# A change to a kernel

A Trainium2 kernel in Tile for eight cores. Each change is traced through the code before it is run; then its result is given, and at the end why.

## The inputs

From the reference program:

~~~python
kernel_name = 'mk_flamingo_gated_d1_seqx_r4_21e41c'
~~~

The reference program's inputs, by name, type and shape, before any split over the cores:

~~~text
x: bfloat16 [8, 256, 512]
ctx_2048: bfloat16 [8, 256, 512]
g_xattn: bfloat16 [1]
g_ffn: bfloat16 [1]
L0_ffn_norm_w: bfloat16 [512]
L0_ffn_gate_w: bfloat16 [16, 512]
L0_ffn_gate_b: bfloat16 [16]
L0_ffn_w1: bfloat16 [16, 1024, 512]
L0_ffn_b1: bfloat16 [16, 1024]
L0_ffn_w2: bfloat16 [16, 512, 512]
L0_ffn_b2: bfloat16 [16, 512]
~~~

## The kernel

This version passes the check below.

~~~python
from concourse import bass, mybir
from concourse.libnrt import PhysicalAddress, get_dma_mask_from_physical, logical_to_physical_core_id
BF = mybir.dt.bfloat16
F32 = mybir.dt.float32
I32 = mybir.dt.int32
U32 = mybir.dt.uint32
ALU = mybir.AluOpType
ACT = mybir.ActivationFunctionType
AX = mybir.AxisListType
GROUP = [list(range(8))]
SILU_CAP = 11.914 / (1.0 + 2.718281828459045 ** -11.914)
def input_shard_spec():
    e8 = ("core_a", "core_b", "hbm")
    return {
        "x": (e8, None, None),
        "ctx_2048": (e8, None, None),
        "L0_ffn_w1": (e8, None, None),
        "L0_ffn_b1": (e8, None),
        "L0_ffn_w2": (e8, None, None),
    }
def kernel(tc, ins, outs):
    nc = tc.nc
    x, ctx = ins["x"], ins["ctx_2048"]
    w1, w2, b1, b2 = ins["L0_ffn_w1"], ins["L0_ffn_w2"], ins["L0_ffn_b1"], ins["L0_ffn_b2"]
    out = outs[0]
    NT = 1024
    DUMP = 512
    t_all = nc.dram_tensor("t_all", [2 * NT, 512], BF)
    dacc = [nc.dram_tensor(f"dacc{b}", [NT + DUMP, 512], BF) for b in range(2)]
    PE = mybir.EngineType.PE
    SYNC = mybir.DependencyInfo(mybir.DependencyClass.Sync, mybir.DependencyReason.DATA)
    NOSYNC = mybir.DependencyInfo(mybir.DependencyClass.NoSync, mybir.DependencyReason.DATA)
    with (
        tc.sbuf_pool(name="const", bufs=1) as cp,
        tc.sbuf_pool(name="work", bufs=2) as wp,
        tc.sbuf_pool(name="wstage", bufs=1) as wsp,
        tc.sbuf_pool(name="moe", bufs=2) as mp,
        tc.psum_pool(name="psmm", bufs=1) as pmm,
    ):
        x_sb = cp.tile([128, 2, 512], BF, name="x_sb")
        c_sb = cp.tile([128, 2, 512], BF, name="c_sb")
        for b in range(2):
            nc.sync.dma_start(out=x_sb[:, b], in_=x[0].rearrange("(p b) f -> p b f", b=2)[:, b])
        nc.scalar.dma_start(out=c_sb[:], in_=ctx[0].rearrange("(p b) f -> p b f", b=2))
        gx = cp.tile([128, 2], BF, name="gx")
        nw4 = cp.tile([4, 128], BF, name="nw4")
        gw = cp.tile([16, 512], BF, name="gw")
        gb = cp.tile([1, 16], BF, name="gb")
        b1r = cp.tile([8, 256], BF, name="b1r")
        b2s = cp.tile([16, 512], BF, name="b2s")
        w1s = wsp.tile([128, 2, 4, 1024], BF, name="w1s")
        w2s = wsp.tile([128, 2, 4, 512], BF, name="w2s")
        nc.scalar.dma_start(out=gx[:, 0:1], in_=ins["g_xattn"][:].unsqueeze(0).to_broadcast([128, 1]))
        nc.scalar.dma_start(out=gx[:, 1:2], in_=ins["g_ffn"][:].unsqueeze(0).to_broadcast([128, 1]))
        nc.sync.dma_start(out=nw4[:], in_=ins["L0_ffn_norm_w"][:].rearrange("(k p) -> k p", p=128))
        nc.sync.dma_start(out=gw[:], in_=ins["L0_ffn_gate_w"][:, :])
        nc.sync.dma_start(out=gb[:], in_=ins["L0_ffn_gate_b"][:].unsqueeze(0))
        nc.sync.dma_start(out=b1r[:], in_=b1[:, :].rearrange("e (c q) -> (e c) q", q=256))
        def load_w1(e, c0, c1):
            return nc.sync.dma_start(out=w1s[:, e, c0:c1], in_=w1[e].rearrange("(c p t) h -> p c (t h)", p=128, t=2)[:, c0:c1])
        def load_w2(e):
            return nc.sync.dma_start(out=w2s[:, e], in_=w2[e].rearrange("(q p) i -> p q i", p=128))
        load_w1(0, 0, 4)
        load_w2(0)
        load_w1(1, 0, 4)
        nc.sync.dma_start(out=b2s[:], in_=b2[:, :])
        NB = 6
        banks = [pmm.tile([128, 512], F32, name=f"mm{i}") for i in range(8)]
        mms, trs = banks[:NB], banks[NB:]
        turn = [0, 0]
        warm = cp.tile([128, 512], BF, name="warm")
        nc.vector.memset(warm[:], 0.5)
        for i in range(8):
            nc.tensor.matmul(banks[i][:], lhsT=warm[:, 0:128], rhs=warm[:], start=True, stop=True)
        def keep_warm(n, data, behind=None):
            bank = next_mm()
            for _ in range(n):
                i = nc.tensor.matmul(bank, lhsT=data[:, 0:128], rhs=data, start=True, stop=True)
                if behind is not None:
                    tc.add_manual_dep(i.ins, behind.ins.name, NOSYNC, reason="order")
        def next_mm():
            turn[0] += 1
            return mms[turn[0] % NB][:]
        def next_tr():
            turn[1] += 1
            return trs[turn[1] % 2][:]
        def next_bf():
            return next_mm().bitcast(BF)
        onesb = cp.tile([128, 128], BF, name="onesb")
        nc.vector.memset(onesb[:], 1.0)
        mhalf = cp.tile([128, 4], F32, name="mhalf")
        nc.vector.memset(mhalf[:], -0.5)
        ident = cp.tile([128, 128], BF, name="ident")
        tri = cp.tile([128, 128], BF, name="tri")
        nc.gpsimd.affine_select(out=ident[:], in_=onesb[:], pattern=[[-1, 128]], compare_op=ALU.is_equal, fill=0.0, base=0, channel_multiplier=1)
        MAGIC = 12582912.0
        tilef = cp.tile([128, 128], BF, name="tilef")
        nc.vector.memset(tilef[:], 1.0 / 128)
        trif = cp.tile([128, 128], BF, name="trif")
        nc.gpsimd.affine_select(out=trif[:], in_=tilef[:], pattern=[[1, 128]], compare_op=ALU.is_gt, fill=0.0, base=0, channel_multiplier=-1)
        tr_ = nc.vector.scalar_tensor_tensor(out=tri[:], in0=ident[:], scalar=64.5 / 128, in1=trif[:], op0=ALU.mult, op1=ALU.add)
        iotf = cp.tile([128, 128], F32, name="iotf")
        nc.gpsimd.iota(iotf[:], pattern=[[1, 128]], base=0, channel_multiplier=0, allow_small_or_imprecise_dtypes=True)
        iota = cp.tile([128, 128], BF, name="iota")
        io_ = nc.vector.tensor_scalar(out=iota[:], in0=iotf[:], scalar1=-1.0 / 128, scalar2=63.5 / 128, op0=ALU.mult, op1=ALU.add)
        hio = cp.tile([128, 8], F32, name="hio")
        nc.gpsimd.iota(hio[:], pattern=[[1, 8]], base=-4095, channel_multiplier=0, allow_small_or_imprecise_dtypes=True)
        hi_ = nc.vector.tensor_scalar(out=hio[:], in0=hio[:], scalar1=MAGIC, scalar2=None, op0=ALU.add)
        vals = cp.tile([128, 2, 2, 8, 3], BF, name="vals")
        for b in range(2):
            nc.gpsimd.iota(vals[:, b, :, :, 0], pattern=[[0, 2], [128, 8]], base=b * NT, channel_multiplier=0, allow_small_or_imprecise_dtypes=True)
            nc.gpsimd.iota(vals[:, b, :, :, 2], pattern=[[0, 2], [0, 8]], base=0, channel_multiplier=1, allow_small_or_imprecise_dtypes=True)
        dump = cp.tile([128, 2, 4], F32, name="dump")
        nc.gpsimd.iota(dump[:], pattern=[[0, 2], [128, 4]], base=NT, channel_multiplier=1, allow_small_or_imprecise_dtypes=True)
        thr = cp.tile([1, 4, 4], F32, name="thr")
        nc.gpsimd.iota(thr[:], pattern=[[0, 4], [128, 4]], base=0, channel_multiplier=0, allow_small_or_imprecise_dtypes=True)
        zero = cp.tile([128, 512], BF, name="zero")
        nc.gpsimd.memset(zero[:], 0.0)
        def order(inst, *befores):
            for o in befores:
                tc.add_manual_dep(inst.ins, o.ins.name, NOSYNC, reason="order")
            return inst
        def clear(b, row, rows, behind):
            zd = nc.sync.dma_start(out=dacc[b][row : row + rows, :].rearrange("(p a) f -> p a f", p=128), in_=zero[:].unsqueeze(1).to_broadcast([128, rows // 128, 512]))
            tc.add_manual_dep(zd.ins, behind.ins.name, SYNC, reason="clear later")
        junk = cp.tile([128, 16], BF, name="junk")
        nc.scalar.activation(out=junk[:], in_=onesb[:, 0:16], func=ACT.Tanh)
        th = cp.tile([128, 2], F32, name="th")
        nc.scalar.activation(out=th[:], in_=gx[:], func=ACT.Tanh)
        thh = cp.tile([128, 1], F32, name="thh")
        nc.scalar.activation(out=thh[:], in_=th[:, 0:1], func=ACT.Copy, scale=0.5)
        st = wp.tile([128, 2, 6], F32, name="stx")
        mvx = wp.tile([128, 2, 2], F32, name="mvx")
        rsx = wp.tile([128, 2], F32, name="rsx")
        vex = wp.tile([128, 2], F32, name="vex")
        q_sb = cp.tile([128, 2, 512], BF, name="q_sb")
        for b in range(2):
            order(nc.vector.bn_stats(out=st[:, b], in_=x_sb[:, b]), *(before if b else (hi_, io_, tr_)))
            nc.vector.bn_aggr(out=mvx[:, b], in_=st[:, b])
            before = (nc.vector.tensor_scalar(out=vex[:, b : b + 1], in0=mvx[:, b, 1:2], scalar1=1e-5, scalar2=None, op0=ALU.add),)
            pw_ = nc.gpsimd.tensor_tensor(out=rsx[:, b : b + 1], in0=vex[:, b : b + 1], in1=mhalf[:, 0:1], op=ALU.pow)
            nc.vector.tensor_scalar(out=q_sb[:, b], in0=x_sb[:, b], scalar1=mvx[:, b, 0:1], scalar2=rsx[:, b : b + 1], op0=ALU.subtract, op1=ALU.mult)
        vt = cp.tile([128, 4, 256], BF, name="vt")
        pvt = next_bf()
        for i in range(4):
            for b in range(2):
                nc.tensor.transpose(pvt[:, i * 256 + b * 128 : i * 256 + b * 128 + 128], c_sb[:, b, i * 128 : i * 128 + 128], ident[:])
        nc.scalar.activation(out=vt[:].rearrange("p a b -> p (a b)"), in_=pvt, func=ACT.Copy, scale=thh[:, 0:1])
        s_sb = cp.tile([128, 4, 512], BF, name="s_sb")
        pss = [next_mm() for i in range(4)]
        for b in range(2):
            for i in range(4):
                qk = nc.tensor.matmul(pss[i], lhsT=q_sb[:, b, i * 128 : i * 128 + 128], rhs=c_sb[:, b], start=b == 0, stop=b == 1)
        for i in range(4):
            tanh = nc.scalar.activation(out=s_sb[:, i], in_=pss[i], func=ACT.Tanh, scale=1.0 / 32.0)
        psmall = next_bf()
        nc.tensor.transpose(psmall[:, 0:4], nw4[:], ident[0:4, 0:4])
        for k in range(4):
            nc.tensor.transpose(psmall[:, 16 + k * 16 : 32 + k * 16], gw[:, k * 128 : k * 128 + 128], ident[0:16, 0:16])
        for tt in range(2):
            nc.tensor.transpose(psmall[:, 96 + tt * 8 : 104 + tt * 8], b1r[:].rearrange("q (p t) -> q t p", t=2)[:, tt], ident[0:8, 0:8])
        nw = cp.tile([128, 4], F32, name="nw")
        order(nc.scalar.activation(out=nw[:], in_=psmall[:, 0:4], func=ACT.Copy), tanh)
        gwt = cp.tile([128, 4, 16], BF, name="gwt")
        for k in range(4):
            nc.scalar.activation(out=gwt[:, k], in_=psmall[:, 16 + k * 16 : 32 + k * 16], func=ACT.Copy, scale=nw[:, k : k + 1])
        b1a = cp.tile([128, 8], F32, name="b1a")
        b1b = cp.tile([128, 8], F32, name="b1b")
        order(nc.scalar.activation(out=b1a[:], in_=psmall[:, 96:104], func=ACT.Copy, scale=1.702), tanh)
        order(nc.scalar.activation(out=b1b[:], in_=psmall[:, 104:112], func=ACT.Copy, bias=1.0), tanh)
        x1 = cp.tile([128, 2, 512], F32, name="x1")
        st1 = wp.tile([128, 2, 6], F32, name="st1")
        mv1 = wp.tile([128, 2, 2], F32, name="mv1")
        vv = wp.tile([128, 2, 2], F32, name="vv")
        rr = wp.tile([128, 2, 2], F32, name="rr")
        t_sb = cp.tile([128, 2, 512], BF, name="t_sb")
        svt = cp.tile([128, 2], F32, name="svt")
        mean1 = cp.tile([128, 2], F32, name="mean1")
        pos_ = []
        for b in range(2):
            po = next_mm()
            order(nc.tensor.matmul(po, lhsT=ident[:], rhs=x_sb[:, b], start=True, stop=False), qk)
            for i in range(4):
                pv = nc.tensor.matmul(po, lhsT=vt[:, i, b * 128 : b * 128 + 128], rhs=s_sb[:, i], start=False, stop=i == 3)
                if b == 1 and i > 0:
                    order(pv, pv0)
            pv0 = pv
            pos_.append(po)
        def normalize(b, stats_after=(), t_after=()):
            order(nc.vector.bn_stats(out=st1[:, b], in_=pos_[b]), *stats_after)
            nc.vector.bn_aggr(out=mv1[:, b], in_=st1[:, b])
            vi = nc.vector.tensor_scalar(out=vv[:, b, 0:1], in0=mv1[:, b, 1:2], scalar1=1.0 + 1e-5, scalar2=1e-10, op0=ALU.mult, op1=ALU.add)
            nc.gpsimd.tensor_tensor(out=rr[:, b, 0:1], in0=vv[:, b, 0:1], in1=mhalf[:, 0:1], op=ALU.pow)
            ti = order(nc.vector.tensor_scalar(out=t_sb[:, b], in0=pos_[b], scalar1=mv1[:, b, 0:1], scalar2=rr[:, b, 0:1], op0=ALU.subtract, op1=ALU.mult), *t_after)
            return vi, ti
        gall = [cp.tile([16, 128], BF, name=f"gall{b}") for b in range(2)]
        gt = [cp.tile([16, 128], BF, name=f"gt{b}") for b in range(2)]
        CW = 256
        delta = [[cp.tile([128, 8, CW], BF, name=f"delta{b}{w}") for w in range(2)] for b in range(2)]
        oall = [[cp.tile([128, 8, CW], BF, name=f"oall{b}{w}") for w in range(2)] for b in range(2)]
        base = cp.tile([128, 2, 512], F32, name="base")
        fin = cp.tile([128, 2, 512], BF, name="fin")
        with tc.collective(
            replica_groups=GROUP, sems=12,
            shared_outs=[t_all[0:NT, :], t_all[NT:, :], gall[0][:], gall[1][:], *[t[:] for g in (delta, oall) for h in g for t in h]],
        ) as cc:
            tt_sb = cp.tile([128, 2, 4, 128], BF, name="tt_sb")
            lg = cp.tile([128, 2, 24], F32, name="lg")
            NEG = -3.0e38
            nc.vector.memset(lg[:], NEG)
            g16 = cp.tile([128, 2, 16], BF, name="g16")
            gsum = wp.tile([128, 2], F32, name="gsum")
            grec = wp.tile([128, 2], F32, name="grec")
            v8 = wp.tile([128, 2, 8], F32, name="v8")
            nv = wp.tile([128, 2], F32, name="nv")
            rp = wp.tile([128, 2, 24], F32, name="rp")
            mk = wp.tile([128, 2, 16], F32, name="mk")
            ex = wp.tile([128, 2, 16], F32, name="ex")
            exm = wp.tile([128, 2, 16], F32, name="exm")
            gbank = {}
            def logits(b):
                gbank[b] = next_mm()
                bank = gbank[b]
                ptt = bank.bitcast(BF)[:, 0:512]
                for k in range(4):
                    nc.tensor.transpose(ptt[:, k * 128 : k * 128 + 128], t_sb[:, b, k * 128 : k * 128 + 128], ident[:])
                nc.vector.tensor_copy(out=tt_sb[:, b].rearrange("p a b -> p (a b)"), in_=ptt)
                plg = bank[:, 256:272]
                for k in range(4):
                    nc.tensor.matmul(plg, lhsT=tt_sb[:, b, k], rhs=gwt[:, k], start=k == 0, stop=False)
                pl = nc.tensor.matmul(plg, lhsT=onesb[0:1, :], rhs=gb[:], start=False, stop=True)
                return pl
            def gate_top(b):
                plg = gbank[b][:, 256:272]
                nc.vector.max(out=v8[:, b], in_=plg)
                nc.vector.tensor_scalar(out=nv[:, b : b + 1], in0=v8[:, b, 0:1], scalar1=-1.0, scalar2=None, op0=ALU.mult)
                nc.vector.tensor_copy(out=lg[:, b, 0:16], in_=plg)
                nc.vector.memset(v8[:, b, 4:8], NEG)
                exi = nc.scalar.activation(out=ex[:, b], in_=plg, func=ACT.Exp, bias=nv[:, b : b + 1])
                nc.vector.match_replace(out=rp[:, b], in_to_replace=v8[:, b], in_values=lg[:, b], imm_value=NEG)
                return exi, nc.vector.tensor_tensor(out=mk[:, b], in0=lg[:, b, 0:16], in1=rp[:, b, 0:16], op=ALU.not_equal)
            def gate_norm(b, before=(), before_pe=(), before_copy=()):
                order(nc.vector.scalar_tensor_tensor(out=exm[:, b], in0=ex[:, b], scalar=1.0, in1=mk[:, b], op0=ALU.mult, op1=ALU.mult, accum_out=gsum[:, b : b + 1]), *before)
                nc.vector.reciprocal(out=grec[:, b : b + 1], in_=gsum[:, b : b + 1])
                nc.vector.tensor_scalar(out=g16[:, b], in0=exm[:, b], scalar1=grec[:, b : b + 1], scalar2=None, op0=ALU.mult)
                pgt = gbank[b].bitcast(BF)[0:16, 640:768]
                pt = order(nc.tensor.transpose(pgt, g16[:, b], ident[:]), *before_pe)
                return order(nc.vector.tensor_copy(out=gt[b][:], in_=pgt), *before_copy), pt
            def send_t(b):
                return cc.remote_dma_broadcast_einops(t_all[b * NT : b * NT + NT, :], t_sb[:, b], remote_sem=cc.sems[b], repeat="R p f -> S (R p) f")
            def send_g(b):
                return cc.remote_dma_broadcast_einops(gall[b][:], gt[b][:], remote_sem=cc.sems[2 + 9 * b], rearrange="R (S e) t -> S (R e) t")
            vi0, _ = normalize(0)
            incs = [send_t(0)]
            pl0 = logits(0)
            exi, _ = gate_top(0)
            gtc, pt0 = gate_norm(0)
            gincs = [send_g(0)]
            _, t1 = normalize(1, (vi0,), (gtc,))
            pl1 = logits(1)
            exi1, mk1 = gate_top(1)
            order(nc.scalar.activation(out=junk[:], in_=ex[:, 1], func=ACT.Silu), exi1)
            incs.append(send_t(1))
            tc.add_manual_dep(load_w2(1).ins, t1.ins.name, SYNC, reason="the tokens first")
            cc.wait_inc(cc.sems[2], gincs[0], acquire=[gall[0][:]])
            cc.wait_inc(cc.sems[0], incs[0], acquire=[t_all[0:NT, :]])
            psv = next_mm()
            for b in range(2):
                for i in range(4):
                    nc.tensor.matmul(psv[:, b : b + 1], lhsT=vt[:, i, b * 128 : b * 128 + 128], rhs=onesb[:, 0:1], start=i == 0, stop=i == 3)
            nc.scalar.activation(out=svt[:], in_=psv[:, 0:2], func=ACT.Copy)
            for b in range(2):
                order(nc.scalar.activation(out=x1[:, b], in_=pos_[b], func=ACT.Identity, bias=svt[:, b : b + 1]), exi)
            w1t = cp.tile([128, 2, 4, 2, 512], BF, name="w1t")
            w2t = cp.tile([128, 2, 4, 512], BF, name="w2t")
            def flip_w1(e, k, behind=None):
                pw = next_tr().bitcast(BF)
                for tt in range(2):
                    for c in range(4):
                        f = nc.tensor.transpose(pw[:, tt * 512 + c * 128 : tt * 512 + c * 128 + 128], w1s[:, e, c, tt * 512 + k * 128 : tt * 512 + k * 128 + 128], ident[:])
                        if behind is not None:
                            tc.add_manual_dep(f.ins, behind.ins.name, NOSYNC, reason="later weights")
                dst = w1t[:, e, k].rearrange("p t i -> p (t i)")
                return nc.scalar.activation(out=dst, in_=pw, func=ACT.Copy, scale=nw[:, k : k + 1])
            def flip_w2(e, k2, behind=None):
                pw = next_tr().bitcast(BF) if e == 0 else next_bf()
                for kk in range(2):
                    for q in range(4):
                        k = k2 * 2 + kk
                        f = nc.tensor.transpose(pw[:, kk * 512 + q * 128 : kk * 512 + q * 128 + 128], w2s[:, e, q, k * 128 : k * 128 + 128], ident[:])
                        if behind is not None:
                            tc.add_manual_dep(f.ins, behind.ins.name, NOSYNC, reason="later weights")
                dst = w2t[:, e, k2 * 2 : k2 * 2 + 2].rearrange("p k d -> p (k d)")
                if e == 1:
                    return nc.vector.tensor_scalar(out=dst, in0=pw, scalar1=1.0 / 1.702, scalar2=None, op0=ALU.mult)
                return nc.scalar.activation(out=dst, in_=pw, func=ACT.Copy, scale=1.0 / 1.702)
            for k in range(4):
                wi = flip_w1(0, k, pv if k < 2 else pl0)
                if k >= 2:
                    order(wi, exi)
            m = cp.tile([128, 2, 8, 2], BF, name="m")
            hr = cp.tile([128, 2, 2, 8], F32, name="hr")
            lo = cp.tile([128, 2, 2, 8], F32, name="lo")
            hi = cp.tile([128, 2, 2, 8], F32, name="hi")
            def marks(b, behind=()):
                pg = next_bf()[:, 0:16]
                mt = order(nc.tensor.transpose(pg, gall[b][:], ident[0:16, 0:16]), *behind)
                pg = pg.rearrange("p (r e) -> p r e", e=2)
                md = nc.vector.tensor_scalar(out=m[:, b], in0=pg, scalar1=0.0, scalar2=None, op0=ALU.is_gt)
                nc.vector.tensor_copy(out=vals[:, b, :, :, 1].rearrange("p e r -> p r e"), in_=pg)
                return mt, md
            def rank(b, then=()):
                pp = next_mm()[:, 0:16].rearrange("p (r e) -> p r e", e=2)
                order(nc.tensor.matmul(pp.rearrange("p r e -> p (r e)"), lhsT=tri[:], rhs=m[:, b].rearrange("p r e -> p (r e)"), start=True, stop=False, skip_group_check=True), *then)
                for r in range(7):
                    pre = nc.tensor.matmul(pp[:, r + 1 : 8], lhsT=tilef[:], rhs=m[:, b, r].unsqueeze(1).to_broadcast([128, 7 - r, 2]), start=False, stop=r == 6, skip_group_check=True)
                hrb, lob, hib = (t[:, b].rearrange("p e r -> p r e") for t in (hr, lo, hi))
                nc.vector.tensor_scalar(out=hrb, in0=pp, scalar1=MAGIC, scalar2=None, op0=ALU.add)
                nc.vector.scalar_tensor_tensor(out=lob, in0=hrb, scalar=-MAGIC, in1=pp, op0=ALU.add, op1=ALU.subtract)
                nc.vector.scalar_tensor_tensor(out=hib, in0=m[:, b], scalar=-4096.0, in1=hrb, op0=ALU.mult, op1=ALU.add)
                return pre
            mt0, md0 = marks(0)
            pre = rank(0)
            gate_norm(1, (md0,), (pre,))
            gincs.append(send_g(1))
            for k in (0, 1, 2):
                flip_w1(1, k, pre)
            amat = cp.tile([128, 2, 2, 8, 128], BF, name="amat")
            hsel = cp.tile([128, 2, 2, 8, 8], BF, name="hsel")
            rmat = cp.tile([128, 2, 2, 8, 3, 8], BF, name="rmat")
            lst = cp.tile([128, 2, 2, 2, 8], F32, name="lst")
            none = cp.tile([128, 2, 2, 8], F32, name="none")
            sidx = cp.tile([128, 2, 2, 8], U32, name="sidx")
            gidx = cp.tile([128, 2, 2, 8], U32, name="gidx")
            def select(b, e, behind=None):
                insts = [nc.vector.tensor_tensor(
                    out=hsel[:, b, e], in0=hio[:].unsqueeze(1).to_broadcast([128, 8, 8]), in1=hi[:, b, e].unsqueeze(2).to_broadcast([128, 8, 8]), op=ALU.is_equal)]
                nc.gpsimd.tensor_tensor(
                    out=rmat[:, b, e], in0=hsel[:, b, e].unsqueeze(2).to_broadcast([128, 8, 3, 8]),
                    in1=vals[:, b, e].unsqueeze(3).to_broadcast([128, 8, 3, 8]), op=ALU.mult)
                for r in range(8):
                    insts.append((nc.gpsimd if (b, e) == (1, 1) else nc.vector).tensor_scalar(out=amat[:, b, e, r], in0=iota[:], scalar1=lo[:, b, e, r : r + 1], scalar2=None, op0=ALU.is_equal))
                if behind is not None:
                    for it in insts:
                        tc.add_manual_dep(it.ins, behind.ins.name, NOSYNC, reason="later list")
                return insts
            def places(b, e):
                pl = next_mm()[:, 0:16]
                for r in range(8):
                    rm = rmat[:, b, e, r].rearrange("p c h -> p (c h)")
                    nc.tensor.matmul(pl, lhsT=amat[:, b, e, r], rhs=rm[:, 0:16], start=r == 0, stop=False, skip_group_check=True)
                    lm = nc.tensor.matmul(pl[:, 0:8], lhsT=amat[:, b, e, r], rhs=rm[:, 16:24], start=False, stop=r == 7, skip_group_check=True)
                last = nc.vector.tensor_copy(out=gidx[:, b, e], in_=pl[:, 0:8])
                nc.vector.tensor_copy(out=lst[:, b, e].rearrange("p c h -> p (c h)"), in_=pl)
                nc.vector.scalar_tensor_tensor(out=none[:, b, e], in0=lst[:, b, e, 1], scalar=0.0, in1=dump[:].rearrange("p a h -> p (a h)"), op0=ALU.is_le, op1=ALU.mult)
                nc.vector.scalar_tensor_tensor(out=sidx[:, b, e], in0=lst[:, b, e, 0], scalar=-float(b * NT), in1=none[:, b, e], op0=ALU.add, op1=ALU.max)
                return last, lm
            a00 = select(0, 0)
            i00, l00 = places(0, 0)
            SEGS = [(0, 0), (0, 1), (1, 0), (1, 1)]
            xgs, gis = {}, []
            def gather(b, e, tiles=range(4)):
                xgs = []
                for ti in tiles:
                    xg = mp.tile([128, 512], BF, name="xg", bufs=8)
                    gi = nc.gpsimd.indirect_dma_start(
                        out=xg[:], out_offset=None, in_=t_all[0 : NT + b * NT, :], in_offset=bass.IndirectOffsetOnAxis(ap=gidx[:, b, e, ti : ti + 1], axis=0))
                    gis.append(gi)
                    xgs.append(xg)
                return xgs
            xgs[0] = gather(*SEGS[0])
            cf = cp.tile([1, 4], F32, name="cf")
            cmx = cp.tile([1, 1], I32, name="cmx")
            extf = cp.tile([1, 18], F32, name="extf")
            exti = cp.tile([1, 18], I32, name="exti")
            def extents(b, *behind):
                ptot = next_mm()[:, 0:2]
                for r in range(8):
                    nc.tensor.matmul(ptot, lhsT=onesb[:], rhs=m[:, b, r], start=r == 0, stop=r == 7, skip_group_check=True)
                own, at = cf[:, b * 2 : b * 2 + 2], b * 9
                order(nc.vector.tensor_copy(out=own, in_=ptot[0:1, :]), *behind)
                ext4 = extf[:, at : at + 8].rearrange("p (a b) -> p a b", b=4)
                nc.vector.tensor_tensor(out=ext4, in0=own.unsqueeze(2).to_broadcast([1, 2, 4]), in1=thr[:, 0:2], op=ALU.is_gt)
                nc.vector.tensor_scalar(out=extf[:, at : at + 8], in0=extf[:, at : at + 8], scalar1=511.0, scalar2=1.0, op0=ALU.mult, op1=ALU.add)
                nc.vector.tensor_scalar(out=ext4[:, :, 0], in0=own, scalar1=1.0, scalar2=512.0, op0=ALU.max, op1=ALU.min)
                src = (0, 13)[b]
                nc.vector.tensor_scalar(out=extf[:, at + 8 : at + 9], in0=extf[:, src : src + 1], scalar1=-256.0, scalar2=1.0, op0=ALU.add, op1=ALU.max)
                nc.vector.tensor_copy(out=exti[:, at : at + 9], in_=extf[:, at : at + 9])
            ENG = {"pe": (nc.tensor, PE), "act": (nc.scalar, mybir.EngineType.Activation), "dve": (nc.vector, mybir.EngineType.DVE)}
            sreg, moves = {}, {}
            def load_extents(idxs):
                for nm, (eng, typ) in ENG.items():
                    regs = nc.values_load_multi_w_load_instructions(
                        exti[0:1, idxs[0] : idxs[-1] + 1], engines=(typ,), min_val=1, max_val=512, skip_runtime_bounds_check_because="clamped to [1, 512] on DVE")[1]
                    use = [i for i in idxs if nm == "pe" or i in (0, 4, 8, 9, 13, 17)]
                    for g in range(0, len(use), 4):
                        ids = use[g : g + 4]
                        for i in ids:
                            sreg[nm, i] = eng.shape_register(i)
                        mv = eng.move_shape([sreg[nm, i] for i in ids], [[(1, regs[i - idxs[0]])] for i in ids])
                        for i in ids:
                            moves[nm, i] = mv
            extents(0, i00)
            select(0, 1)
            cc.wait_inc(cc.sems[11], gincs[1], acquire=[gall[1][:]])
            flip_w1(1, 3, l00)
            mt1, _ = marks(1, (l00,))
            keep_warm(2, amat[:, 0, 0, 0:4].rearrange("p r s -> p (r s)"), mt1)
            next_mm()
            i01, l01 = places(0, 1)
            pre1 = rank(1, (l01,))
            keep_warm(1, amat[:, 0, 1, 0:4].rearrange("p r s -> p (r s)"), pre1)
            load_extents(list(range(9)))
            select(1, 0)
            xts, acts = {}, {}
            x0 = [cp.tile([128, 4, n], BF, name=f"x0{h}") for h, n in enumerate((128, 128, 256))]
            xgs[1] = gather(*SEGS[1])
            for q in range(8):
                clear(0, q * 128, 128, gis[q])
            def after(inst, nm, idx):
                tc.add_manual_dep(inst.ins, moves[nm, idx].ins.name, mybir.DependencyInfo(mybir.DependencyClass.NoSync, mybir.DependencyReason.DATA), reason="shape register")
            def matmul(out, lhsT, rhs, k, idx):
                if idx is None:
                    return nc.tensor.matmul(out, lhsT=lhsT, rhs=rhs, start=k == 0, stop=k == 3)
                else:
                    after(nc.tensor.matmul(out.shape_from_register(sreg["pe", idx]), lhsT=lhsT, rhs=rhs.shape_from_register(sreg["pe", idx]), start=k == 0, stop=k == 3), "pe", idx)
            def flip_tile(xt, xg, ti, on_dve=False):
                pt = next_tr().bitcast(BF)[:, 0:512].rearrange("p (k s) -> p k s", k=4)
                for k in range(4):
                    f = nc.tensor.transpose(pt[:, k], xg[:, k * 128 : k * 128 + 128], ident[:])
                if on_dve:
                    nc.vector.tensor_copy(out=xt[:, :, ti * 128 : ti * 128 + 128], in_=pt)
                else:
                    nc.scalar.activation(out=xt[:, :, ti * 128 : ti * 128 + 128], in_=pt, func=ACT.Copy)
                return f
            def xt_tile():
                return mp.tile([128, 4, 512], BF, name="xt", bufs=2)
            def act_tile():
                return mp.tile([128, 4, 512], BF, name="act", bufs=2)
            gcs = [cp.tile([128, 512], BF, name=f"gc{i}") for i in range(3)]
            bbs = [cp.tile([128, 512], BF, name=f"bb{i}") for i in range(3)]
            for t in gcs + bbs:
                order(nc.gpsimd.memset(t[:], 0.0), pw_)
            gturn = [0]
            def hidden(dst, pab, biases, g, aps_of=None, marks=None):
                gturn[0] += 1
                width = dst.shape[-1]
                gc, bb = gcs[gturn[0] % 3][:, 0:width], bbs[gturn[0] % 3][:, 0:width]
                part = aps_of or (lambda ap, eng: ap)
                i1 = nc.scalar.activation(out=part(g, "act"), in_=part(pab[0], "act"), func=ACT.Silu, scale=1.702, bias=biases[0])
                i2 = nc.vector.tensor_scalar(out=part(bb, "dve"), in0=part(pab[1], "dve"), scalar1=biases[1], scalar2=8.0, op0=ALU.add, op1=ALU.min)
                i3 = nc.vector.tensor_scalar(out=part(gc, "dve"), in0=part(g, "dve"), scalar1=SILU_CAP, scalar2=None, op0=ALU.min)
                if marks is not None:
                    after(i1, "act", marks)
                    after(i2, "dve", marks)
                    after(i3, "dve", marks)
                return nc.vector.scalar_tensor_tensor(out=dst, in0=bb, scalar=-6.0, in1=gc, op0=ALU.max, op1=ALU.mult)
            last_act = [None]
            def mlp1(b, e, xt, act, io, half=None):
                c0, width = (0, 512) if half is None else ((0, 128), (128, 128), (256, 256), (0, 256))[half]
                dyn = half in (None, 2)
                seg = b * 9 + e * 4 if half is None else b * 9 + 8
                x_at = c0 if xt.shape[-1] == 512 else 0
                pab = []
                for tt in range(2):
                    pa = next_mm()[:, 0:width]
                    for k in range(4):
                        mm = matmul(pa, w1t[:, e, k, tt, io * 128 : io * 128 + 128], xt[:, k, x_at : x_at + width], k, seg if dyn else None)
                    pab.append(pa)
                g = mp.tile([128, 512], BF, name="g", bufs=3)[:, 0:width]
                j = e * 4 + io
                last_act[0] = hidden(
                    act[:, io, c0 : c0 + width], pab, (b1a[:, j : j + 1], b1b[:, j : j + 1]), g,
                    (lambda ap, eng: ap.shape_from_register(sreg[eng, seg])) if dyn else None, seg if dyn else None)
                return mm
            def mlp2(b, e, act, tiles, first=0):
                seg = b * 9 + e * 4
                pys = {ti: next_mm() for ti in tiles}
                order = [(ti, k) for ti in tiles for k in range(4)]
                for ti, k in order:
                    matmul(pys[ti], act[:, k, ti * 128 : ti * 128 + 128], w2t[:, e, k], k, seg + ti if ti > 0 else None)
                for ti in tiles:
                    yt = mp.tile([128, 512], BF, name="yt", bufs=4)
                    nc.scalar.activation(out=yt[:], in_=pys[ti], func=ACT.Copy, scale=lst[:, b, e, 1, ti : ti + 1])
                    sc = nc.gpsimd.indirect_dma_start(
                        out=dacc[b][:, :], out_offset=bass.IndirectOffsetOnAxis(ap=sidx[:, b, e, ti : ti + 1], axis=0), in_=yt[:], in_offset=None,
                        compute_op=ALU.add,
                    )
                    key = f"sc{b}{e}"
                    tc.add_to_no_dep_group(key, sc.ins)
                    if ti != first:
                        tc.declare_no_dep(sc.ins, group=key, reason="tiles of one expert scatter to distinct rows")
            def overflow():
                gov = cp.tile([128, 2, 2, 4], U32, name="gov")
                gat = cp.tile([128, 2, 2, 4], F32, name="gat")
                sov = [cp.tile([128, 2, 2, 4], U32, name=f"sov{b}") for b in range(2)]
                for b in range(2):
                    nc.vector.tensor_copy(out=gov[:, :, b], in_=gidx[:, b, :, 4:8])
                    nc.vector.tensor_copy(out=gat[:, :, b], in_=lst[:, b, :, 1, 4:8])
                    nc.vector.tensor_copy(out=sov[b][:, :, b], in_=sidx[:, b, :, 4:8])
                    nc.vector.tensor_copy(out=sov[b][:, :, 1 - b], in_=dump[:])
                flat = lambda t: t[:].rearrange("p e b t -> p (e b t)")
                w1f = w1t[:].rearrange("p e k t i -> p (e k t i)")
                w2f = w2t[:].rearrange("p e k d -> p (e k d)")
                xg = cp.tile([128, 512], BF, name="xgo")
                xt = cp.tile([128, 4, 128], BF, name="xto")
                act = cp.tile([128, 4, 128], BF, name="acto")
                yt = cp.tile([128, 512], BF, name="yto")
                gcol = cp.tile([128, 1], U32, name="gcol")
                scol = [cp.tile([128, 1], U32, name=f"scol{b}") for b in range(2)]
                with tc.For_i(0, 2, 1) as e:
                    with tc.For_i(0, 8, 1) as j:
                        at = bass.ds(e * 8 + j, 1)
                        nc.vector.tensor_copy(out=gcol[:], in_=flat(gov)[:, at])
                        for b in range(2):
                            nc.vector.tensor_copy(out=scol[b][:], in_=flat(sov[b])[:, at])
                        nc.gpsimd.indirect_dma_start(out=xg[:], out_offset=None, in_=t_all[:, :], in_offset=bass.IndirectOffsetOnAxis(ap=gcol[:], axis=0))
                        flip_tile(xt, xg, 0)
                        for io in range(4):
                            pab = []
                            for tt in range(2):
                                pa = next_mm()[:, 0:128]
                                for k in range(4):
                                    nc.tensor.matmul(pa, lhsT=w1f[:, bass.ds(e * 4096 + (k * 1024 + tt * 512 + io * 128), 128)], rhs=xt[:, k], start=k == 0, stop=k == 3)
                                pab.append(pa)
                            g = mp.tile([128, 128], BF, name="go", bufs=1)
                            jo = bass.ds(e * 4 + io, 1)
                            hidden(act[:, io], pab, (b1a[:, jo], b1b[:, jo]), g[:])
                        py = next_mm()
                        for k in range(4):
                            nc.tensor.matmul(py, lhsT=act[:, k], rhs=w2f[:, bass.ds(e * 2048 + k * 512, 512)], start=k == 0, stop=k == 3)
                        nc.scalar.activation(out=yt[:], in_=py, func=ACT.Copy, scale=flat(gat)[:, at])
                        for b in range(2):
                            nc.gpsimd.indirect_dma_start(
                                out=dacc[b][:, :], out_offset=bass.IndirectOffsetOnAxis(ap=scol[b][:], axis=0), in_=yt[:], in_offset=None,
                                compute_op=ALU.add,
                            )
            xincs = {}
            def send(b):
                for w in range(2):
                    xincs[b, w] = cc.remote_dma_broadcast_einops(delta[b][w][:], dacc[b][0:NT, w * CW : w * CW + CW], remote_sem=cc.sems[3 + 2 * b + w], rearrange="R (S p) f -> S p R f")
            def receive(b):
                for w in range(2):
                    cc.wait_inc(cc.sems[3 + 2 * b + w], xincs[b, w], acquire=[delta[b][w][:]], acquire_for_writing=[dacc[b][0:NT, :]])
            def to_rank0(b, w, cols):
                for arm in tc.SwitchCoreId([mybir.EngineType.Pool]):
                    rank = arm.logical % 8
                    dst = PhysicalAddress.from_phys(logical_to_physical_core_id(arm.logical - rank, arm.node_id_4), node_id=arm.node_id_4)
                    masks = [
                        get_dma_mask_from_physical(logical_to_physical_core_id(arm.logical - rank + r, arm.node_id_4), logical_to_physical_core_id(arm.logical - rank, arm.node_id_4))
                        for r in range(8)
                    ]
                    sem = cc.sems[7 + 2 * b + w]
                    cc.remote_dma(oall[b][w][:, rank], fin[:, b, cols], remote_sem=sem, pid=dst.pnc, routing_id=dst.rid, dma_engine_mask=masks[rank])
                    if rank == 0:
                        cc.wait_inc(sem, sum(bin(m).count("1") for m in masks), acquire=[oall[b][w][:]])
            NV = 2
            part4 = cp.tile([128, 4, CW], F32, name="part4")
            part2 = cp.tile([128, 2, CW], F32, name="part2")
            part1 = cp.tile([128, CW], F32, name="part1")
            def piece(b, w, total, rest):
                cols = slice(w * CW, w * CW + CW)
                return nc.vector.scalar_tensor_tensor(out=fin[:, b, cols], in0=total, scalar=th[:, 1:2], in1=rest, op0=ALU.mult, op1=ALU.add)
            def sums0():
                for w in range(2):
                    d = delta[0][w]
                    order(nc.vector.tensor_tensor(out=part4[:], in0=d[:, 0:4], in1=d[:, 4:8], op=ALU.add), last_act[0])
                    nc.vector.tensor_tensor(out=part2[:], in0=part4[:, 0:2], in1=part4[:, 2:4], op=ALU.add)
                    nc.vector.tensor_tensor(out=part1[:], in0=part2[:, 0], in1=part2[:, 1], op=ALU.add)
                    piece(0, w, part1[:], base[:, 0, w * CW : w * CW + CW])
            def sums1(w):
                d = delta[1][w]
                pd = next_mm()[:, 0:CW]
                for r in range(8 - NV):
                    nc.tensor.matmul(pd, lhsT=ident[:], rhs=d[:, r], start=r == 0, stop=r == 7 - NV)
                rest = part2[:, w]
                first = nc.vector.tensor_tensor(out=rest, in0=d[:, 6], in1=d[:, 7], op=ALU.add)
                if w == 1:
                    tc.add_manual_dep(first.ins, done1.ins.name, NOSYNC, reason="first columns first")
                nc.vector.scalar_tensor_tensor(out=rest, in0=rest, scalar=th[:, 1:2], in1=base[:, 1, w * CW : w * CW + CW], op0=ALU.mult, op1=ALU.add)
                return piece(1, w, pd, rest)
            def store(b, w):
                cols = slice(w * CW, w * CW + CW)
                to_rank0(b, w, cols)
                with tc.If(pid == 0):
                    nc.sync.dma_start(out=out[:, :, :].rearrange("r (p b) f -> p b r f", b=2)[:, b, :, cols], in_=oall[b][w][:])
            pid = nc.sync.partition_id()
            def step(s, extra=None, hooks={}):
                acts[s] = act_tile()
                if s + 1 < 4:
                    xts[s + 1] = xt_tile()
                for i in range(4):
                    if s + 1 < 4 and i == 3:
                        flip_tile(xts[s + 1], xgs[s + 1][3], 3)
                    mlp1(*SEGS[s], xts[s], acts[s], i)
                    if s + 1 < 4 and i < 3:
                        flip_tile(xts[s + 1], xgs[s + 1][i], i)
                    if i < 2:
                        mlp2(*SEGS[s - 1], acts[s - 1], [2 * i])
                    if s == 2 and i == 0:
                        check_overflow()
                    if i < 2:
                        mlp2(*SEGS[s - 1], acts[s - 1], [2 * i + 1])
                    if extra:
                        extra.pop(0)()
                    if s == 1 and i < 2:
                        flip_w2(1, i)
                    if i in hooks:
                        hooks[i]()
            acts[0], xts[1] = act_tile(), xt_tile()
            flip_tile(x0[0], xgs[0][0], 0)
            flip_tile(x0[1], xgs[0][1], 0)
            for h in range(3):
                for i in range(4):
                    if h == 2 and i == 3:
                        flip_tile(xts[1], xgs[1][3], 3)
                    mm = mlp1(*SEGS[0], x0[h], acts[0], i, h)
                    if h == 0 and i % 2 == 1:
                        flip_tile(x0[2], xgs[0][2 + i // 2], i // 2)
                    if h in (0, 1) and i == 0:
                        flip_w2(0, h, mm)
                    if h == 1 and i == 1:
                        places(1, 0)
                        cc.wait_inc(cc.sems[1], incs[1], acquire=[t_all[NT:, :]])
                        xgs[2] = gather(*SEGS[2])
                        for q in range(4):
                            clear(1, q * 256, 256, gis[8 + q])
                        for it in select(1, 1):
                            if it.ins.engine == mybir.EngineType.Pool:
                                order(it, gis[11])
                    if h == 2 and i < 3:
                        flip_tile(xts[1], xgs[1][i], i)
            def last_list():
                places(1, 1)
                load_extents(list(range(9, 18)))
                xgs[3] = gather(*SEGS[3])
            def base_scales():
                nc.vector.tensor_scalar(out=vv[:, :, 1], in0=mv1[:, :, 1], scalar1=1e-5, scalar2=None, op0=ALU.add)
                nc.gpsimd.tensor_tensor(out=rr[:, :, 1], in0=vv[:, :, 1], in1=mhalf[:, 0:2], op=ALU.pow)
                nc.vector.tensor_tensor(out=mean1[:], in0=mv1[:, :, 0], in1=svt[:], op=ALU.add)
            ybs = [cp.tile([128, 512], F32, name=f"yb{b}") for b in range(2)]
            def base_y(b):
                nc.vector.tensor_scalar(out=ybs[b][:], in0=x1[:, b], scalar1=mean1[:, b : b + 1], scalar2=rr[:, b, 1:2], op0=ALU.subtract, op1=ALU.mult)
            def base_b2(b):
                pb = next_mm()
                nc.tensor.matmul(pb, lhsT=gt[b][:], rhs=b2s[:], start=True, stop=True)
                nc.vector.tensor_tensor(out=ybs[b][:], in0=ybs[b][:], in1=pb, op=ALU.add)
            def base_x(b):
                nc.vector.scalar_tensor_tensor(out=base[:, b], in0=ybs[b][:], scalar=th[:, 1:2], in1=x1[:, b], op0=ALU.mult, op1=ALU.add)
            base_ops = [base_scales] + [lambda f=f, b=b: f(b) for b in range(2) for f in (base_y, base_b2, base_x)]
            def rest_of_counts():
                extents(1)
                nc.vector.tensor_reduce(out=cmx[:], in_=cf[:], op=ALU.max, axis=AX.X)
            def check_overflow():
                ovf = nc.values_load(cmx[0:1, 0:1], min_val=0, max_val=NT)
                with tc.If(ovf > 512):
                    overflow()
                tc.no_sync_barrier()
            step(1, base_ops, {0: rest_of_counts, 1: last_list})
            step(2, base_ops, {1: lambda: send(0)})
            acts[3] = act_tile()
            for i in range(4):
                mlp1(*SEGS[3], xts[3], acts[3], i, 3)
                if i < 2:
                    mlp2(*SEGS[2], acts[2], [2 * i])
                    mlp2(*SEGS[2], acts[2], [2 * i + 1])
            receive(0)
            for i in range(4):
                mlp1(*SEGS[3], xts[3], acts[3], i, 2)
                if i in (1, 3):
                    mlp2(*SEGS[3], acts[3], [i // 2], 0)
            for ti in (3, 2):
                mlp2(*SEGS[3], acts[3], [ti], 0)
            keep_warm(24, warm[:])
            sums0()
            send(1)
            for w in range(2):
                store(0, w)
            receive(1)
            for w in range(2):
                done1 = sums1(w)
                store(1, w)
~~~

## The check

Each version is built for the chip and then run in the instruction-level simulator with its race detector on. The run must end, and the outputs must be finite and agree with the reference within bounds. A version can fail by a data race, a semaphore race, a deadlock, NaN or inf, wrong values, a read of memory that it has not written, or a refusal by the build. The simulator fills memory that was never written with NaN and refuses most reads of bytes that still belong to an earlier tile. Tile gives a tile its slot at its first write; tiles of one tag take their slots in the order in which the code first writes them, while other ready work may be reordered; a deadlock over slots is found when the kernel is built.

## Change 1, to the kernel above

~~~diff
--- before.py
+++ after.py
@@ -273,7 +273,7 @@
                 order(nc.scalar.activation(out=x1[:, b], in_=pos_[b], func=ACT.Identity, bias=svt[:, b : b + 1]), exi)
             w1t = cp.tile([128, 2, 4, 2, 512], BF, name="w1t")
             w2t = cp.tile([128, 2, 4, 512], BF, name="w2t")
-            def flip_w1(e, k, behind=None):
+            def flip_w1(e, k, behind=None, want_pe=False):
                 pw = next_tr().bitcast(BF)
                 for tt in range(2):
                     for c in range(4):
@@ -281,7 +281,8 @@
                         if behind is not None:
                             tc.add_manual_dep(f.ins, behind.ins.name, NOSYNC, reason="later weights")
                 dst = w1t[:, e, k].rearrange("p t i -> p (t i)")
-                return nc.scalar.activation(out=dst, in_=pw, func=ACT.Copy, scale=nw[:, k : k + 1])
+                wi = nc.scalar.activation(out=dst, in_=pw, func=ACT.Copy, scale=nw[:, k : k + 1])
+                return f if want_pe else wi
             def flip_w2(e, k2, behind=None):
                 pw = next_tr().bitcast(BF) if e == 0 else next_bf()
                 for kk in range(2):
@@ -321,10 +322,11 @@
                 return pre
             mt0, md0 = marks(0)
             pre = rank(0)
-            gate_norm(1, (md0,), (pre,))
+            f10 = flip_w1(1, 0, pre, True)
+            _, pt1 = gate_norm(1, (md0,), (f10,))
             gincs.append(send_g(1))
-            for k in (0, 1, 2):
-                flip_w1(1, k, pre)
+            for k in (1, 2):
+                flip_w1(1, k, pt1)
             amat = cp.tile([128, 2, 2, 8, 128], BF, name="amat")
             hsel = cp.tile([128, 2, 2, 8, 8], BF, name="hsel")
             rmat = cp.tile([128, 2, 2, 8, 3, 8], BF, name="rmat")
@@ -612,8 +614,6 @@
             flip_tile(x0[1], xgs[0][1], 0)
             for h in range(3):
                 for i in range(4):
-                    if h == 2 and i == 3:
-                        flip_tile(xts[1], xgs[1][3], 3)
                     mm = mlp1(*SEGS[0], x0[h], acts[0], i, h)
                     if h == 0 and i % 2 == 1:
                         flip_tile(x0[2], xgs[0][2 + i // 2], i // 2)
@@ -628,8 +628,8 @@
                         for it in select(1, 1):
                             if it.ins.engine == mybir.EngineType.Pool:
                                 order(it, gis[11])
-                    if h == 2 and i < 3:
-                        flip_tile(xts[1], xgs[1][i], i)
+                    if (h, i) in ((1, 2), (1, 3), (2, 0), (2, 1)):
+                        flip_tile(xts[1], xgs[1][(2 * h + i) % 4], (2 * h + i) % 4)
             def last_list():
                 places(1, 1)
                 load_extents(list(range(9, 18)))
~~~

### Trace

1. Hunks in order.
 - `flip_w1` gains `want_pe`. The ACT copy is stored in `wi`, and the return is `f` (last PE transpose) or `wi`. It touches the `trs` banks, `w1s` and `w1t`.
 - After `rank(0)`: `flip_w1(1, 0, pre, True)` is traced before `gate_norm(1, ...)`. The gate's PE transpose is ordered behind `f10` instead of `pre`, and flips k=1,2 go behind `pt1` instead of `pre`.
 - In the h/i loop: the `h == 2 and i == 3` call `flip_tile(xts[1], xgs[1][3], 3)` is removed.
 - The `h == 2 and i < 3` flips are replaced by a tuple test with index `(2 * h + i) % 4`. It touches `xts[1]` (tag `xt`, bufs=2), `xgs[1]` (tag `xg`, bufs=8) and the `trs` banks.

2. Are the new names valid instructions? `f` is bound in the inner loop and holds the transpose with tt=1, c=3. `gate_norm` ends in `return order(nc.vector.tensor_copy(...)), pt`, and `order` returns its instruction, so `_, pt1 = ...` unpacks a copy and a PE transpose. Both have `.ins`. Calls without `want_pe` still get `wi`, which `order(wi, exi)` needs. This closes.

3. Could the new ordering edges form a cycle? The PE chain is `pre` -> eight transposes of flip (1,0) -> `pt1` -> flips (1,1) and (1,2). `pt1` needs `g16[:, 1]`, hence `exm`, which is ordered after `md0` on DVE. `md0` needs `mt0`, and `mt0` is a PE transpose before `rank(0)`, whose input `m[:, 0]` is `md0`'s output. None of these waits on flip (1,0). Flip (1,0) needs `w1s[:, 1]`, loaded unconditionally by `load_w1(1, 0, 4)`, and a `trs` bank freed by the ACT copy of flip (0,2), which is ordered behind `exi` of batch 0. `exi` precedes the whole group. The graph stays acyclic.

4. Do the banks move? `turn[1]` is advanced only by `next_tr`, and `gate_norm` calls neither `next_tr` nor `next_mm`. Flips (0,0..3),(1,0),(1,1),(1,2) take `trs` indices 1,0,1,0,1,0,1 as before. `pgt` lies in `gbank[1]` at bf16 columns 640..767, bytes 1280..1535, while `plg` is fp32 columns 256..271, bytes 1024..1087. The transpose clears the bank's has_written bits, but the logits group there had already ended with `stop=True` in `logits(1)`. Nothing accumulates afterwards until a new group starts. No conflict arises.

5. Does `send_g(1)` still see its data? It reads `gt[1]`, written by the DVE copy inside `gate_norm`, and it is traced after that call. The wait `cc.wait_inc(cc.sems[11], gincs[1], ...)` is unchanged, and `2 + 9 * 1 = 11`. The semaphore count is untouched.

6. Now the moved tile flips, with the loop run by hand.
 - h=0: i=0..3 give no tuple match.
 - h=1, i=2: `(2*1+2)%4 = 4%4 = 0`. Tile 0, `xts[1]` columns 0..127.
 - h=1, i=3: `5%4 = 1`. Tile 1, columns 128..255.
 - h=2, i=0: `(4+0)%4 = 0`. Tile 0 again.
 - h=2, i=1: `5%4 = 1`. Tile 1 again.
 - h=2, i=2,3: no call.
 
 The old code wrote tiles 0, 1, 2 and 3. Now columns 256..511 receive nothing from this loop.

7. Does another line write those columns of `xts[1]`? The tile is made at `acts[0], xts[1] = act_tile(), xt_tile()`. In `step(1)`, `xts[s + 1] = xt_tile()` makes `xts[2]`, and the flips there are `flip_tile(xts[s + 1], xgs[s + 1][i], i)`, which write only `xts[2]`. The `x0` flips write their own tiles. `overflow` uses `xto`. So tiles 2 and 3 of `xts[1]` are never written.

8. Who reads them? `step(1)` runs `mlp1(*SEGS[1], xts[1], acts[1], i)` with half=None, so c0=0, width=512 and seg=0*9+1*4=4. `matmul` uses `rhs.shape_from_register(sreg["pe", 4])`, so the moving operand covers as many columns as extent 4 says. `extents(0)` makes it `max(count,1)` then `min(512)` for the core's second expert, from `ext4[:, :, 0]`. A count above 256 reaches column 256 and beyond.

9. Can that count stay at or below 256 on all eight cores? Batch 0 has 1024 tokens, and the top 4 of 16 experts are kept (`v8[:, b, 4:8]` set to NEG). The total is 4096 assignments, mean 256 per expert. For all eight second experts to be at most 256, every one would have to sit on one side of the mean. With ordinary routing spread some core exceeds it almost surely. The exact counts depend on drawn inputs that are not printed.

10. What do those bytes hold? `xts[1]` is the first tile of tag `xt`, so its slot in pool `moe` has no earlier `xt` tile in it. The columns are never-written SBUF, filled with NaN by the simulator. The matmul reads them as its moving operand, and whatever NaN would do in `pab` and `hidden` lies behind that read. The unwritten read comes first.

11. Does flipping tiles 0 and 1 twice add a fault? Each repeat writes the same values from the same `xg` before `step(1)` reads, so it is harmless. `xgs[1][2]` and `xgs[1][3]` are gathered but never read. Their slots are reused by later gathers, a write after a write that Tile orders. Slot count is 8 with 4+4 live, so no slot deadlock follows.

12. Weighing: the gate and weight reordering is sound. The index `(2*h+i)%4` repeats 0,1 instead of continuing with 2,3, leaving half of `xts[1]` unwritten, and the first `mlp1` of `step(1)` on a core with more than 256 tokens for its second expert reads it. The forecast is a read of never-written memory.

Verdict before the run: it reads memory that it has not written, or goes out of bounds (chance of passing: 3 in 100).

### Result

The version read memory that it had not written, or went out of bounds.

~~~text
concourse.bass_interp.WorkerFailure: Worker process crashed during simulation: 6 (exit code 1), 7 (exit code 1), 8 (exit code 1)
Worker 6 raised RuntimeError: Attempt to read data for sbuf tensor xt_700 (id: 115) accessed memory that's partially uninitialized
(The other workers' errors are in this exception's `raised`, and on stderr.)
~~~

## Trying a fix

Steps 6 and 7 of the trace find this fault. The tensor `xt_700` in Worker 6's error is an `xt` tile, very likely `xts[1]`: `(2 * h + i) % 4` yields 0, 1, 0, 1. The repair must supply 0, 1, 2, 3 at the same four loop positions.

~~~diff
--- before.py
+++ after.py
@@ -630,5 +630,5 @@
                                 order(it, gis[11])
                     if (h, i) in ((1, 2), (1, 3), (2, 0), (2, 1)):
-                        flip_tile(xts[1], xgs[1][(2 * h + i) % 4], (2 * h + i) % 4)
+                        flip_tile(xts[1], xgs[1][(i + 2) % 4], (i + 2) % 4)
             def last_list():
                 places(1, 1)
~~~

At (1, 2), (1, 3), (2, 0) and (2, 1), `(i + 2) % 4` gives 0, 1, 2 and 3, so all 512 columns of `xts[1]` are written before `step(1)`. The number of `next_tr` calls stays at four. `gather(*SEGS[3])` reuses the slots of `xgs[1]` only after these reads. The remaining risk is an ordering fault in the earlier flips or in the moved gate transpose, hidden by the first failure; the trace found none there. Chance of passing: 93 in 100.

The patched version passed the check.

The patched version passed, so the patch cures the fault: the four moved flips stay at their loop positions and now write all four parts of `xts[1]`, and nothing of the change is given up. It was not run on a chip. The run bears out the forecast that no ordering fault was hidden behind the first failure, for these inputs only. The gate and weight hunk ran together with the moved flips, so no run tested it alone.

## Why change 1 failed

The deciding rule is in the check: a version can fail by a read of memory that it has not written, as here the matmul's read of `xts[1]` does. Before the change, the `h == 2` flips wrote each of the four parts once, so every column that the shape register of `seg` = 4 could reach was written. Only the index differs between the failing and the passing version, so `xt_700` is `xts[1]`. The message names workers 6, 7 and 8 and prints only Worker 6's error. It does not show whether the other five had an extent of at most 256 or were stopped before that read.

A chip would be harmed too (not run): the matmul takes whatever SBUF holds in those columns, and the results for tokens in slots 256 onward of that expert are scaled and added into `dacc[0]`.

The trace in hindsight. The forecast was right, by the right cause. Steps 6, 7 and 8 decided it and hold: the index run by hand, the search for another writer, and the read width tied to extent 4. Recounted: 1024 tokens times 4 over 16 experts is 256, and the `trs` order 1,0,1,0,1,0,1 holds. Step 9 rested on a guess about routing spread, since the drawn counts are not printed; Worker 6's error shows that at least one core read past column 255. The reordering of steps 3 to 5 also stands in the patched version, which passed in the simulator.

To carry over. When a tile's parts are written in an unrolled loop under a computed index, evaluate the index for every iteration that writes and check that the results cover each part the later read can reach, at the largest register-held extent.
